# Second graph-attention phase: layer-norm moments of batches 2 to 7 moved from VectorE batch statistics to ScalarE accumulating activations

A Trainium2 kernel in raw Bass, reviewed for correctness before it was run.

## The reference

~~~python
import numpy as np
import jax
import jax.numpy as jnp
def _softmax(x, axis=-1):
    return jax.nn.softmax(x, axis=axis)
def _gelu(x):
    return jax.nn.gelu(x, approximate=True)
def _silu(x):
    return jax.nn.silu(x)
def _sigmoid(x):
    return jax.nn.sigmoid(x)
def _layernorm(x, axis=-1, eps=1e-05):
    m = jnp.mean(x, axis=axis, keepdims=True)
    v = jnp.var(x, axis=axis, keepdims=True)
    return (x - m) / jnp.sqrt(v + eps)
def _scatter_add(tgt, idx, src, axis=0):
    return tgt.at[idx].add(src)
def _segment_sum(src, seg, n):
    return jax.ops.segment_sum(src, seg, n)
kernel_name = 'mk_adj_ffn_d2_adj_r2_04e87b'
def setup_inputs(seed: int=0):
    np.random.seed(seed)
    _w = jnp.asarray
    def _rec_inputs():
        import jax
        import jax.numpy as jnp
        _gk = jax.random.key(seed)
        x = -0.0005207 + 1.001 * jax.random.normal(jax.random.fold_in(_gk, 1), (8, 1024, 128), jnp.float32)
        _a = jax.random.bernoulli(jax.random.fold_in(_gk, 2), 0.0078125, (8, 1024, 1024))
        adj = _a.astype(jnp.int32)
        return (x, adj)
    x, adj = _rec_inputs()
    def _L0_gnn_setup():
        import jax, jax.numpy as jnp
        import numpy as np
        B, N, F = (4, 1024, 128)
        NEG = -9000000000000000.0
        key = jax.random.key(seed)
        k1, k2, k3, k4 = jax.random.split(key, 4)
        x = jax.random.normal(k1, (B, N, F), dtype=jnp.float32)
        adj = jax.random.randint(k2, (B, N, N), 0, 2, dtype=jnp.int32)
        W = jax.random.normal(k3, (F, F), dtype=jnp.float32) * 0.07
        a = jax.random.normal(k4, (2 * F, 1), dtype=jnp.float32) * 0.07
        return {'x': x, 'adj': adj, 'W': W, 'a': a}
    _L0_gnn_all = _L0_gnn_setup()
    _L0_gnn_in = {k: v for k, v in _L0_gnn_all.items() if k in ('W', 'a')}
    del _L0_gnn_all
    def _L0_ffn_setup():
        import jax, jax.numpy as jnp
        import numpy as np
        E = 8
        K = 2
        D = 128
        H = 256
        DOUT = 128
        EPS = 1e-05
        key = jax.random.key(seed)
        ks = jax.random.split(key, 9)
        s = 0.02
        return {'x': jax.random.normal(ks[0], (4, 4096, D), jnp.float32), 'gamma': 1.0 + 0.05 * jax.random.normal(ks[1], (D,), jnp.float32), 'beta': 0.05 * jax.random.normal(ks[2], (D,), jnp.float32), 'Wr': 0.01 * jax.random.normal(ks[3], (D, E), jnp.float32), 'br': jnp.zeros((E,), jnp.float32), 'W1': s * jax.random.normal(ks[4], (E, D, H), jnp.float32), 'b1': s * jax.random.normal(ks[5], (E, H), jnp.float32), 'W2': s * jax.random.normal(ks[6], (E, H, DOUT), jnp.float32), 'b2': s * jax.random.normal(ks[7], (E, DOUT), jnp.float32)}
    _L0_ffn_all = _L0_ffn_setup()
    _L0_ffn_in = {k: v for k, v in _L0_ffn_all.items() if k in ('gamma', 'beta', 'Wr', 'br', 'W1', 'b1', 'W2', 'b2')}
    del _L0_ffn_all
    def _L1_gnn_setup():
        import jax, jax.numpy as jnp
        import numpy as np
        B, N, D_IN, D_OUT, H = (8, 512, 128, 128, 8)
        HD = D_OUT // H
        ALPHA = 0.2
        key = jax.random.key(seed)
        k1, k2, k3, k4 = jax.random.split(key, 4)
        h = jax.random.normal(k1, (B, N, D_IN), dtype=jnp.float32)
        adj_mask = jax.random.randint(k2, (B, N, N), 0, 2, dtype=jnp.int64)
        idx = jnp.arange(N)
        adj_mask = adj_mask.at[:, idx, idx].set(1)
        lim_W = float(np.sqrt(6.0 / (D_IN + D_OUT)))
        W = jax.random.uniform(k3, (D_IN, D_OUT), minval=-lim_W, maxval=lim_W, dtype=jnp.float32)
        lim_a = float(np.sqrt(6.0 / (2 * HD + 1)))
        a = jax.random.uniform(k4, (2 * HD,), minval=-lim_a, maxval=lim_a, dtype=jnp.float32)
        return {'h': h, 'adj_mask': adj_mask, 'W': W, 'a': a}
    _L1_gnn_all = _L1_gnn_setup()
    _L1_gnn_in = {k: v for k, v in _L1_gnn_all.items() if k in ('W', 'a')}
    del _L1_gnn_all
    def _L1_ffn_setup():
        import jax, jax.numpy as jnp
        import numpy as np
        TOP_K = 2
        LN_EPS = 1e-05
        key = jax.random.key(seed)
        ks = jax.random.split(key, 8)
        B, S, D, E, H = (16, 512, 128, 8, 512)
        x = jax.random.normal(ks[0], (B, S, D), dtype=jnp.float32)
        Wr = jax.random.normal(ks[1], (D, E), dtype=jnp.float32) * 0.1
        br = jnp.zeros((E,), dtype=jnp.float32)
        ln_g = jnp.ones((E, D), dtype=jnp.float32)
        ln_b = jnp.zeros((E, D), dtype=jnp.float32)
        W1 = jax.random.normal(ks[2], (E, D, H), dtype=jnp.float32) * (1.0 / np.sqrt(D))
        b1 = jnp.zeros((E, H), dtype=jnp.float32)
        W2 = jax.random.normal(ks[3], (E, H, D), dtype=jnp.float32) * (1.0 / np.sqrt(H))
        b2 = jnp.zeros((E, D), dtype=jnp.float32)
        return {'x': x, 'Wr': Wr, 'br': br, 'ln_g': ln_g, 'ln_b': ln_b, 'W1': W1, 'b1': b1, 'W2': W2, 'b2': b2}
    _L1_ffn_all = _L1_ffn_setup()
    _L1_ffn_in = {k: v for k, v in _L1_ffn_all.items() if k in ('Wr', 'br', 'ln_g', 'ln_b', 'W1', 'b1', 'W2', 'b2')}
    del _L1_ffn_all
    return {'x': x, 'adj': adj, 'L0_gnn_W': _L0_gnn_in['W'], 'L0_gnn_a': _L0_gnn_in['a'], 'L0_ffn_gamma': _L0_ffn_in['gamma'], 'L0_ffn_beta': _L0_ffn_in['beta'], 'L0_ffn_Wr': _L0_ffn_in['Wr'], 'L0_ffn_br': _L0_ffn_in['br'], 'L0_ffn_W1': _L0_ffn_in['W1'], 'L0_ffn_b1': _L0_ffn_in['b1'], 'L0_ffn_W2': _L0_ffn_in['W2'], 'L0_ffn_b2': _L0_ffn_in['b2'], 'L1_gnn_W': _L1_gnn_in['W'], 'L1_gnn_a': _L1_gnn_in['a'], 'L1_ffn_Wr': _L1_ffn_in['Wr'], 'L1_ffn_br': _L1_ffn_in['br'], 'L1_ffn_ln_g': _L1_ffn_in['ln_g'], 'L1_ffn_ln_b': _L1_ffn_in['ln_b'], 'L1_ffn_W1': _L1_ffn_in['W1'], 'L1_ffn_b1': _L1_ffn_in['b1'], 'L1_ffn_W2': _L1_ffn_in['W2'], 'L1_ffn_b2': _L1_ffn_in['b2']}
def reference(x, adj, L0_gnn_W, L0_gnn_a, L0_ffn_gamma, L0_ffn_beta, L0_ffn_Wr, L0_ffn_br, L0_ffn_W1, L0_ffn_b1, L0_ffn_W2, L0_ffn_b2, L1_gnn_W, L1_gnn_a, L1_ffn_Wr, L1_ffn_br, L1_ffn_ln_g, L1_ffn_ln_b, L1_ffn_W1, L1_ffn_b1, L1_ffn_W2, L1_ffn_b2):
    import jax
    import jax.numpy as jnp
    def _L0_gnn_ref(x, adj, W, a):
        import jax, jax.numpy as jnp
        import numpy as np
        B, N, F = (4, 1024, 128)
        NEG = -9000000000000000.0
        h = jnp.einsum('bnf,fg->bng', x, W)
        f_src = h @ a[:F, 0]
        f_dst = h @ a[F:, 0]
        e = jax.nn.relu(f_src[:, :, None] + f_dst[:, None, :])
        att = jnp.where(adj > 0, e, NEG)
        att = jax.nn.softmax(att, axis=2)
        h_prime = jnp.einsum('bnm,bmf->bnf', att, h)
        return jax.nn.elu(h_prime)
    def _L0_ffn_ref(x, gamma, beta, Wr, br, W1, b1, W2, b2):
        import jax, jax.numpy as jnp
        import numpy as np
        E = 8
        K = 2
        D = 128
        H = 256
        DOUT = 128
        EPS = 1e-05
        mu = jnp.mean(x, axis=-1, keepdims=True)
        var = jnp.mean(jnp.square(x - mu), axis=-1, keepdims=True)
        xn = (x - mu) * jax.lax.rsqrt(var + EPS) * gamma + beta
        logits = jnp.einsum('bsd,de->bse', xn, Wr) + br
        top_vals, top_idx = jax.lax.top_k(logits, K)
        w = jax.nn.softmax(top_vals, axis=-1)
        w_full = jnp.einsum('bsk,bske->bse', w, jax.nn.one_hot(top_idx, E, dtype=w.dtype))
        y = jnp.zeros(x.shape[:-1] + (DOUT,), x.dtype)
        for e in range(E):
            h = jax.nn.gelu(jnp.einsum('bsd,dh->bsh', xn, W1[e]) + b1[e], approximate=False)
            y_e = jnp.einsum('bsh,hd->bsd', h, W2[e]) + b2[e]
            y = y + y_e * w_full[..., e, None]
        return y
    def _L1_gnn_ref(h, adj_mask, W, a):
        import jax, jax.numpy as jnp
        import numpy as np
        B, N, D_IN, D_OUT, H = (8, 512, 128, 128, 8)
        HD = D_OUT // H
        ALPHA = 0.2
        b, n, _ = h.shape
        Wh = (h @ W).reshape(b, n, H, HD).transpose(0, 2, 1, 3)
        a1, a2 = (a[:HD], a[HD:])
        e1 = jnp.einsum('bhnd,d->bhn', Wh, a1)
        e2 = jnp.einsum('bhnd,d->bhn', Wh, a2)
        e = e1[:, :, :, None] + e2[:, :, None, :]
        mask = adj_mask[:, None, :, :] == 0
        e = jnp.where(mask, -jnp.inf, e)
        e = jnp.where(e >= 0, e, ALPHA * e)
        attn = jax.nn.softmax(e, axis=-1)
        h_prime = jnp.einsum('bhij,bhjd->bhid', attn, Wh)
        return h_prime.transpose(0, 2, 1, 3).reshape(b, n, D_OUT)
    def _L1_ffn_ref(x, Wr, br, ln_g, ln_b, W1, b1, W2, b2):
        import jax, jax.numpy as jnp
        import numpy as np
        TOP_K = 2
        LN_EPS = 1e-05
        B, S, D = x.shape
        N = B * S
        xt = x.reshape(N, D)
        logits = xt @ Wr + br
        probs = jax.nn.softmax(logits, axis=-1)
        top_p, top_idx = jax.lax.top_k(probs, TOP_K)
        weights = top_p / top_p.sum(axis=-1, keepdims=True)
        mu = xt.mean(axis=-1, keepdims=True)
        var = ((xt - mu) ** 2).mean(axis=-1, keepdims=True)
        xn = (xt - mu) * jax.lax.rsqrt(var + LN_EPS)
        xe = xn[None, :, :] * ln_g[:, None, :] + ln_b[:, None, :]
        h = jax.nn.gelu(jnp.einsum('end,edh->enh', xe, W1) + b1[:, None, :], approximate=False)
        y = jnp.einsum('enh,ehd->end', h, W2) + b2[:, None, :]
        y_tok = jnp.transpose(y, (1, 0, 2))
        sel = jnp.take_along_axis(y_tok, top_idx[:, :, None], axis=1)
        out = (weights[:, :, None] * sel).sum(axis=1)
        return out.reshape(B, S, D)
    x = x + _L0_gnn_ref(_layernorm(x, axis=-1), adj, L0_gnn_W, L0_gnn_a)
    x = x + _L0_ffn_ref(_layernorm(x, axis=-1), L0_ffn_gamma, L0_ffn_beta, L0_ffn_Wr, L0_ffn_br, L0_ffn_W1, L0_ffn_b1, L0_ffn_W2, L0_ffn_b2)
    x = x + _L1_gnn_ref(_layernorm(x, axis=-1), adj, L1_gnn_W, L1_gnn_a)
    x = x + _L1_ffn_ref(_layernorm(x, axis=-1), L1_ffn_Wr, L1_ffn_br, L1_ffn_ln_g, L1_ffn_ln_b, L1_ffn_W1, L1_ffn_b1, L1_ffn_W2, L1_ffn_b2)
    return x
_drawn_inputs = setup_inputs
def setup_inputs(seed=0):
    import zlib
    import numpy as np
    out = dict(_drawn_inputs(seed))
    spreads = {'L0_ffn_br': (0.0, 0.1),
     'L1_ffn_br': (0.0, 0.1),
     'L1_ffn_ln_g': (1.0, 0.2),
     'L1_ffn_ln_b': (0.0, 0.1),
     'L1_ffn_b1': (0.0, 0.1),
     'L1_ffn_b2': (0.0, 0.1)}
    factors = {'L0_ffn_gamma': 4.993, 'L0_ffn_beta': 3.989, 'L0_ffn_b1': 3.936}
    for name, (base, spread) in spreads.items():
        noise = np.random.default_rng([zlib.crc32(name.encode()), seed]).standard_normal(out[name].shape)
        drawn = base * np.exp(spread * noise) if base else spread * noise
        out[name] = jnp.asarray(drawn.astype(out[name].dtype))
    for name, factor in factors.items():
        out[name] = (out[name] * factor).astype(out[name].dtype)
    return out
~~~

## The kernel before

This version passed the check below.

Parts that the change does not touch are left out, as marked.

~~~python
import concourse.bass as bass
from concourse import mybir
from contextlib import ExitStack
P = 128
B, N, D = 8, 1024, 128
NT = N // P
HALF = N // 2
EPS = 1e-5
FP32, FP32R, BF16 = mybir.dt.float32, mybir.dt.float32r, mybir.dt.bfloat16
FP8, I32, U32 = mybir.dt.float8e4, mybir.dt.int32, mybir.dt.uint32
ALU = mybir.AluOpType
ACT = mybir.ActivationFunctionType
AX = mybir.AxisListType
def wait(eng, s, v):
    if not isinstance(v, int) or v > 0:
        eng.wait_ge(s, v)
def hold(eng, *waits):
    for s, v in waits:
        wait(eng, s, v)
    eng.nop(nofuse=True)
RW = 144
TB = 256
TT = TB // P
NB = B * N * 2 // TB + 7
ES = B * N + TB
DUMMY = 8 * ES
ROWS = DUMMY + TB
SKIP = 1 << 20
E = 8
NR = 12
EXW = 256 // P + 2 + D
MOST = B * N // TB
# ... lines 33 to 35 left out
def router(nc, sb, sem, K, L, px, Wr, br, W1, b1, W2, b2, gamma, beta, RB, ex, padt, G, over, tb):
    last = L == 1
    H = W1.shape[2]
    HB = H // P
    EX = HB + 2 + D
    x_sb, ident, tab = K["x"], K["ident"], K["tab"]
    rows_d, pk_d = K["xs_dram"], K["pk_dram"][L]
    S = lambda n: sem(f"r{L}_{n}")
    T = lambda n, s, d: sb(f"r{L}_{n}", s, d)
# ... lines 45 to 349 left out
def phase_blocks(nc, sb, pb, sem, K, L, Wr, br, W1, b1, W2, b2, gamma, beta):
    H = W1.shape[2]
    HB = H // P
    EX = HB + 2 + D
    NM = NB * HB
    AHEAD, SKEW, GS, XB, WB, YB, TR = 3, 3, 6, 16, 8, 6, 4
# ... lines 356 to 358 left out
    S = lambda n: sem(f"f{L}_{n}")
    T = lambda n, s, d: sb(f"f{L}_{n}", s, d)
# ... lines 361 to 382 left out
    with nc.Block() as block:
        @block.sync
        def _(sp):
# ... lines 386 to 398 left out
            for b in range(B if last else 0):
                wait(sp, s_add, 2 * (b - 1))
                sp.dma_start(yb[:, b % 2, :, :, :], y_d[b * N:(b + 1) * N, :, :].rearrange("(t p) k d -> p t k d", p=P)).then_inc(s_yl[b % 2], 16)
                if b:
                    sp.wait_ge(s_add, 2 * b)
                    sp.dma_start(K["out"][:, (b - 1) * NT:b * NT, :], x_sb[:, (b - 1) * NT:b * NT, :]).then_inc(s_out, 16)
            if last:
                sp.wait_ge(s_add, 2 * B)
                sp.dma_start(K["out"][:, (B - 1) * NT:B * NT, :], x_sb[:, (B - 1) * NT:B * NT, :]).then_inc(s_out, 16)
                sp.wait_ge(s_out, 16 * B)
        @block.gpsimd
        def _(pool):
            for i in range(NB):
                pool.wait_ge(s_ysc, i + 1)
                for r in range(TT):
                    pool.indirect_dma_start(y_d.rearrange("n k d -> (n k) d"), bass.IndirectOffsetOnAxis(ap=Xb[:, i % XB, r, D:D + 1].bitcast(U32), axis=0),
                                            ys[:, i % YB, r, :], None, bounds_check=2 * B * N - 1, oob_is_err=False).then_inc(s_ys[i % YB], 16)
        @block.vector
        def _(dve):
# ... lines 418 to 442 left out
            for b in range(B if last else 0):
                dve.wait_ge(s_yl[b % 2], 16 * (b // 2 + 1))
                xb = x_sb[:, b * NT:(b + 1) * NT, :]
                dve.tensor_tensor(xb, xb, yb[:, b % 2, :, 0, :], ALU.add).then_inc(s_add, 1)
                dve.wait_ge(s_add, 2 * b + 1)
                dve.tensor_tensor(xb, xb, yb[:, b % 2, :, 1, :], ALU.add).then_inc(s_add, 1)
        @block.tensor
        def _(pe):
            def transpose_block(i):
                pe.wait_ge(s_X[i % XB], 16 * (i // XB + 1))
                wait(pe, s_XT, 2 * (i - 1))
                for r in range(TT):
                    ins = pe.transpose(xps[i % 2][:, r * P:(r + 1) * P], Xb[:, i % XB, r, 0:D], ident[:, :])
                ins.then_inc(s_xp, 1)
            def hidden(m):
                i, k = m // HB, m % HB
# ... lines 459 to 484 left out
        def _(act):
            def split_x(i):
                act.wait_ge(s_xp, i + 1)
                act.wait_ge(s_W[i % WB], 16 * (i // WB + 1))
                scale, bias = ex[:, i % WB, HB:HB + 1], ex[:, i % WB, HB + 1:HB + 2]
                wait(act, s_h, (i - TR + 1) * HB)
                act.activation(XTh[:, i % TR, :], xps[i % 2][:, :], ACT.Identity, scale=scale, bias=bias).then_inc(s_XT, 1)
                wait(act, s_XTl, i - 1)
                act.activation(XTf[:, i % 2, :], xps[i % 2][:, :], ACT.Identity, scale=scale, bias=bias).then_inc(s_XT, 1)
            def split_w(i):
                act.wait_ge(s_W[i % WB], 16 * (i // WB + 1))
                wait(act, s_h, (i - TR + 1) * HB)
                act.activation(w1h[:, i % TR, :], w1[:, i % WB, :], ACT.Copy).then_inc(s_wh, 1)
            for i in range(AHEAD):
                split_w(i)
                split_x(i)
            for m in range(NM):
                i, k = m // HB, m % HB
                act.wait_ge(s_h, m + 1)
                wait(act, s_y, m - GS + 1)
                act.activation(g[:, m % GS, :], hps[m % 4][:, :], ACT.Gelu, bias=ex[:, i % WB, k:k + 1]).then_inc(s_g, 1)
                if k == 0 and i + AHEAD < NB:
                    split_x(i + AHEAD)
                if k == HB // 2 and i + AHEAD < NB:
                    split_w(i + AHEAD)
def phase_gat0(nc, sb, pb, sem, K, x_dram, adj, W, a, layer, matrices):
# ... lines 511 to 517 left out
    V = sb("V", [P, 2, NT, D + 1], FP32)
# ... lines 519 to 529 left out
    F = sb("F", [P, 2, NT], FP32)
    Wext = sb("Wext", [P, D + 2], FP32)
    WT = sb("WT", [P, D], FP32)
# ... lines 533 to 546 left out
    HG = [(0, 3), (3, 3), (6, 2)]
    out = [pb(f"attout{i}", [P, 512], FP32) for i in range(3)]
    CE = D + 2
    scratch = raw[:, :, :].rearrange("p t j -> p (t j)").bitcast(FP32)
    R = router(nc, sb, sem, K, 0, sbc, *layer, RB=2,
               ex=att[:, :, :, :].rearrange("p s t d -> p (s t d)")[:, 0:E * EXW].rearrange("p (e w) -> p e w", w=EXW),
               padt=scratch[:, 0:TT * RW].rearrange("p (r w) -> p r w", w=RW),
               G=scratch[:, N:N + 2 * NB * (E - 1)].rearrange("p (k n e) -> p k n e", k=2, e=E - 1),
# ... lines 555 to 575 left out
    LAST, END = B - 1, B
# ... lines 577 to 579 left out
    with nc.Block() as block:
        @block.sync
        def _(sp):
            def load(c):
                for t in range(NT):
                    wait(sp, s_clip, (c - 1) * NT + t + 1)
                    sp.dma_start(raw[:, t, :], adj_v[bass.ds(c, 1), t, :, :].rearrange("o p j -> (o p) j")).then_inc(s_raw[t], 16)
            sp.dma_start(x_sb[:, 0:NT, :], x_v[:, 0:NT, :]).then_inc(s_x0, 16)
            sp.dma_start(Wext[:, 0:D], W).then_inc(s_w, 16)
            sp.dma_start(a2[:, 0:1], a[0:D, :]).then_inc(s_w, 16)
            sp.dma_start(a2[:, 1:2], a[D:2 * D, :]).then_inc(s_w, 16)
            load(0)
            sp.dma_start(x_sb[:, NT:B * NT, :], x_v[:, NT:B * NT, :]).then_inc(s_xr, 16)
            R.sp_setup(sp)
            def pack(L):
# ... lines 595 to 618 left out
        def _(pool):
# ... lines 620 to 623 left out
            def deviation(c):
                pool.wait_ge(s_var, c + 1)
                pool.tensor_tensor(rstd[:, :, :], mv[:, :, 1:2], powc[:, :, :], ALU.pow).then_inc(s_rstd, 1)
            def step(b, r, q, done, work, prepare):
                if b == -1:
# ... lines 629 to 662 left out
        def _(dve):
# ... lines 664 to 670 left out
            def weights(b, s, hf):
# ... lines 672 to 675 left out
                ins.then_inc(s_Pt[hf], 1)
            def moments(c):
                xt = lambda t: x_sb[:, bass.ds(c * NT + t, 1), :].rearrange("p o d -> p (o d)")
                for t in range(NT):
# ... lines 680 to 682 left out
                for t in range(NT):
                    ins = dve.bn_aggr(mv[:, t, :], stats[:, t, :])
                ins.then_inc(s_m, 1)
                dve.wait_ge(s_m, c + 1)
                dve.tensor_scalar(mv[:, :, 1:2], mv[:, :, 1:2], EPS, None, ALU.add).then_inc(s_var, 1)
            def normalise(c):
                xt = lambda t: x_sb[:, bass.ds(c * NT + t, 1), :].rearrange("p o d -> p (o d)")
                dve.wait_ge(s_rstd, c + 1)
                wait(dve, s_xp, c * 2)
                for t in range(NT):
                    ins = dve.tensor_scalar(xl[:, t, :], xt(t), mv[:, t, 0:1], rstd[:, t, :], ALU.subtract, ALU.mult)
                    if t % 4 == 3:
                        ins.then_inc(s_xl, 1)
            def clip_adj(c, hf):
                for t in range(4 * hf, 4 * hf + 4):
# ... lines 698 to 700 left out
            def largest(c):
                dve.wait_ge(s_V, c * 3 + 3)
                dve.reduce_max(dmax[:, 0:1], dcol[:, :], AX.X).then_inc(s_dm, 1)
                dve.wait_ge(s_dm, c + 1)
                dve.tensor_scalar(diag[:, :], ident[:, :], dmax[:, 0:1], None, ALU.mult).then_inc(s_dg, 1)
                wait(dve, s_hs, c)
                dve.reduce_sum(vsum[:, :], V[:, c % 2, :, 0:D].rearrange("p t d -> p d t"), AX.X).then_inc(s_vs, 1)
            def collect_largest(c):
                dve.wait_ge(s_mx, c + 1)
                dve.reduce_max(dmax[:, 1:2], misc[:, 2 * P:3 * P], AX.X).then_inc(s_dM, 1)
                dve.wait_ge(s_dM, c + 1)
                dve.tensor_scalar(ndmax[:, :], dmax[:, 1:2], -1.0, None, ALU.mult).then_inc(s_nd, 1)
            def finish(b, s, g):
                t0, n = HG[g]
                d = out[g][:, 0:n * (D + 1)].rearrange("p (t c) -> p t c", c=D + 1)[:, :, D]
                dve.wait_ge(s_out, b * NT + t0 + n)
                dve.tensor_scalar(lone[:, t0:t0 + n], d, 0.0, None, ALU.is_equal).then_inc(s_den, 1)
                dve.wait_ge(s_den, b * 6 + 2 * g + 1)
                dve.scalar_tensor_tensor(den[:, t0:t0 + n], lone[:, t0:t0 + n], float(N), d, ALU.mult, ALU.add).then_inc(s_den, 1)
# ... lines 720 to 723 left out
            def update(b, s):
# ... lines 725 to 730 left out
                dve.wait_ge(s_full, b + 1)
                dve.tensor_scalar(neg[:, :, :], att[:, s, :, :], 0.0, None, ALU.min).then_inc(s_neg, 1)
                xb = x_sb[:, bass.ds(b * NT, NT), :].rearrange("p t d -> p (t d)")
                dve.scalar_tensor_tensor(xb, att[:, s, :, :].rearrange("p t d -> p (t d)"), 0.0, xb, ALU.max, ALU.add).then_inc(s_up, 1)
# ... lines 735 to 806 left out
        def _(pe):
# ... lines 808 to 828 left out
            def project(c, f, part):
                if part < 2:
                    g = part
                    if g == 0:
                        wait(pe, s_hsum, c)
                        wait(pe, s_dM, c)
                    pe.wait_ge(s_xl, c * 2 + g + 1)
                    wait(pe, s_xT, c * 2 + g)
                    for t in range(4):
                        ins = pe.transpose(misc[:, t * P:(t + 1) * P], xl[:, g * 4 + t, :], ident[:, :])
                    ins.then_inc(s_xp, 1)
                elif part < 5:
                    g = part - 2
                    t0, n = HG[g]
                    pe.wait_ge(s_xT, c * 2 + 2)
                    wait(pe, s_V, c * 3 + g)
                    for t in range(n):
                        ins = pe.matmul(misc[:, t * CE:(t + 1) * CE], xT[:, (t0 + t) * P:(t0 + t + 1) * P], Wext[:, :], start=True, stop=True)
                    ins.then_inc(s_hp, 1)
                elif part == 5:
                    wait(pe, s_u, c * 3)
# ... lines 850 to 854 left out
                    for hf in range(2):
                        pe.matmul(sbc[hf][:, :], Wsrc[:, :], xT[:, hf * HALF:(hf + 1) * HALF], start=True, stop=True).then_inc(s_sbc, 1)
                else:
                    pe.wait_ge(s_vs, c + 1)
# ... lines 859 to 900 left out
        def _(act):
# ... lines 902 to 909 left out
            def evacuate_xT(c, g):
                act.wait_ge(s_xp, c * 2 + g + 1)
                wait(act, s_sbc, c * 2)
                act.activation(xT[:, g * 512:(g + 1) * 512], misc[:, :], ACT.Copy).then_inc(s_xT, 1)
            def values(c, f, g):
                t0, n = HG[g]
                act.wait_ge(s_hp, c * 3 + g + 1)
                hv = misc[:, 0:n * CE].rearrange("p (t c) -> p t c", c=CE)
                act.activation(V[:, f, t0:t0 + n, 0:D], hv[:, :, 0:D], ACT.Copy)
                act.activation(dcol[:, t0:t0 + n], hv[:, :, D + 1], ACT.Copy).then_inc(s_V, 1)
            def total(c, f):
                act.wait_ge(s_hs, c + 1)
                wait(act, s_full, c - 1)
                act.activation(hsum[:, f, :], misc[:, 0:D], ACT.Copy).then_inc(s_hsum, 1)
            def factors(c, f):
                act.wait_ge(s_dM, c + 1)
                wait(act, s_Pt[1], c - 1)
                for hf in range(2):
                    act.wait_ge(s_sbc, c * 2 + hf + 1)
                    act.activation(u[:, f, hf * HALF:(hf + 1) * HALF], sbc[hf][:, :], ACT.Relu, bias=dmax[:, 1:2]).then_inc(s_u, 1)
                act.wait_ge(s_u, c * 3 + 2)
                act.activation(u[:, f, :], u[:, f, :], ACT.Exp, scale=-1.0).then_inc(s_u, 1)
                act.wait_ge(s_nd, c + 1)
                act.wait_ge(s_u, c * 3 + 3)
                act.activation(F[:, f, :], dcol[:, :], ACT.Exp, bias=ndmax[:, :]).then_inc(s_F, 1)
            def scale(b, s, g):
                t0, n = HG[g]
# ... lines 937 to 941 left out
                for t in range(t0, t0 + n):
                    c0 = (t - t0) * (D + 1)
                    act.activation(att[:, s, t, :], out[g][:, c0:c0 + D], ACT.Copy, scale=rden[:, t:t + 1]).then_inc(s_att, 1)
            def negative(b):
                act.wait_ge(s_neg, b)
# ... lines 947 to 995 left out
                    if t == 6 and prepare:
                        total(b + 1, 1 - s)
            steps(step)
def phase_gat1(nc, sb, pb, sem, K, W, a, layer):
    NH, HD, ALPHA = 8, D // 8, 0.2
    C = HD + 1
    ONE = 0x38383838
    STEEP = 1e20
    BY_DVE = (2, 2, 2, 1) * (NH // 4)
    E2, E1R = slice(0, NH), slice(32, 32 + NH)
    x_sb, ident = K["x"], K["ident"]
    mask_dram = K["mask_dram"]
    S = lambda n: sem(f"g1_{n}")
    T = lambda n, s, d: sb(f"g1_{n}", s, d)
    mask = T("mask", [P, 2, NT, N], FP8)
    near = T("near", [P, 3, NT, N], FP8)
    s_row = T("s_row", [P, 3, N], FP32)
    e1T = T("e1T", [32 + NH, N], FP32)
    rows_dram = K["rows_dram"]
    xl = T("xl", [P, NT, D], FP32)
    xT = T("xT", [P, 2, N], FP32)
    stats = T("stats", [P, NT, 6], FP32)
    mv = T("mv", [P, B * NT, 2], FP32)
    rstd = T("rstd", [P, B * NT], FP32)
    powc = T("powc", [P, NT], FP32)
    y_d = K["y_dram"]
    yb = near[:, 1:3, :, :].rearrange("p s t n -> p (s t n)").bitcast(FP32).rearrange("p (s t k d) -> p s t k d", s=2, k=2, d=D)
    Wext = T("Wext", [P, D + 2 * NH], FP32)
    ab = T("ab", [P, 2 * HD], FP32)
    We = T("We", [P, 32 + NH], FP32)
    ones8 = T("ones8", [NH, P], FP32)
    largest2 = T("largest2", [NH, 1], FP32)
    diag2 = T("diag2", [NH, NH], FP32)
    hV = T("hV", [P, NT, D + 2 * NH], FP32)
    nd = T("nd", [P, 2, NT, NH], FP32)
    steep = T("steep", [P, 2, NT, NH], FP32)
    dmax = T("dmax", [P, NH], FP32)
    zz = T("zz", [P, 4, NT, NH], FP32)
    wtmp = zz[:, :, :, :].rearrange("p k t h -> p (k t h)").rearrange("p (k d) -> p k d", d=D)
    FF = T("FF", [P, 2, NT, NH], FP32)
    EE = T("EE", [P, 2, 2, NT, NH], FP32)
    g32 = T("g32", [P, NT, NH, 2 * C], FP32)
    G = T("G", [P, 2, NT, NH, 3, 2 * C], BF16)
    Af = T("Af", [P, 2, NT, NH, C], FP32)
    Bf = T("Bf", [P, 2, NT, NH, 2 * C], FP32)
    t1 = T("t1", [P, NT, NH, C], FP32)
    t2 = T("t2", [P, NT, NH, C], FP32)
    rden = T("rden", [P, NT, NH, 1], FP32)
    misc = pb("g1_misc", [P, 512], FP32)
    e1_ps = pb("g1_e1_ps", [P, 2, 512], FP32)
    ap = pb("g1_ap", [P, 512], FP32)
    bp = [pb(f"g1_bp{i}", [P, 2, 512], FP32) for i in range(2)]
    HG = [(0, 3), (3, 3), (6, 2)]
    CE = D + 2 * NH
    MX = e1_ps[:, 0, 0:NH]
    early = G[:, :, :, :, :, :].rearrange("p s t h k c -> p (s t h k c)").bitcast(FP32)
    late = Bf[:, :, :, :, :].rearrange("p s t h c -> p (s t h c)")
    EX = layer[2].shape[2] // P + 2 + D
    R = router(nc, sb, sem, K, 1, [e1_ps[:, 0, :], e1_ps[:, 1, :]], *layer, RB=2,
               ex=early[:, 0:E * EX].rearrange("p (e w) -> p e w", w=EX),
               padt=late[:, 0:TT * RW].rearrange("p (r w) -> p r w", w=RW),
               G=late[:, N:N + 2 * NB * (E - 1)].rearrange("p (k n e) -> p k n e", k=2, e=E - 1),
               over=late[:, 2 * N:2 * N + E * MOST].rearrange("p (e m) -> p e m", m=MOST),
               tb=late[:, 3 * N:3 * N + 5 * NB].rearrange("p (k n) -> p k n", n=NB))
    s_c, s_w, s_ws, s_mask = S("c"), S("w"), S("ws"), S("mask")
    s_add, s_st, s_m, s_var, s_rstd, s_xl, s_xp, s_xT, s_hp, s_hV = (S(n) for n in "add st m var rstd xl xp xT hp hV".split())
    s_yl = [S(f"yl{i}") for i in range(2)]
    s_lo, s_dg, s_mx, s_dM, s_nd, s_zf, s_zd, s_z, s_F, s_E, s_we = (S(n) for n in "lo dg mx dM nd zf zd z F E we".split())
    s_gv, s_g32, s_hi, s_rem, s_mid, s_G = (S(n) for n in "gv g32 hi rem mid G".split())
    s_row_ready = [S(f"row{i}") for i in range(3)]
    s_e1p, s_e1, s_e1st, s_cmp, s_cmpA, s_near, s_bp, s_Bf, s_ap, s_Af = (S(n) for n in "e1p e1 e1st cmp cmpA near bp Bf ap Af".split())
    s_prod, s_sum, s_rden, s_on, s_x = (S(n) for n in "prod sum rden on x".split())
    E1, LARGEST, BROADCAST, EVAC_E1 = 1, 4, 5, 7
    NORM, TRANSPOSE, EVAC_XT, PROJECT, EVAC_H, STEEPNESS, EXPONENTS, FACTORS, SCALED, HIGH, MIDDLE, REMAINDER, LOW = \
        4, (6, 8), (13, 15), (0, 2, 4), (3, 5, 7), 7, 8, 13, 10, 15, 17, 13, 15
    def combine(eng, b, s):
        eng.wait_ge(s_Bf, (b + 1) * 2 * NH)
        eng.wait_ge(s_Af, (b + 1) * NT)
        eng.wait_ge(s_E, (b + 1) * 2)
        wait(eng, s_x, b)
        eb = lambda k: EE[:, s, k, :, :].unsqueeze(3).to_broadcast([P, NT, NH, C])
        eng.tensor_tensor(t1[:, :, :, :], Bf[:, s, :, :, 0:C], eb(0), ALU.mult).then_inc(s_prod, 1)
        eng.tensor_tensor(t2[:, :, :, :], Af[:, s, :, :, :], Bf[:, s, :, :, C:2 * C], ALU.subtract).then_inc(s_prod, 1)
        eng.wait_ge(s_prod, b * 3 + 2)
        eng.tensor_tensor(t2[:, :, :, :], t2[:, :, :, :], eb(1), ALU.mult).then_inc(s_prod, 1)
        eng.wait_ge(s_prod, b * 3 + 3)
        eng.tensor_tensor(t1[:, :, :, :], t1[:, :, :, :], t2[:, :, :, :], ALU.add).then_inc(s_sum, 1)
# ... lines 1083 to 1093 left out
    LAST, END = B - 1, B
# ... lines 1095 to 1098 left out
    with nc.Block() as block:
        @block.sync
        def _(sp):
            def load_outputs(b):
                wait(sp, s_add, 2 * (b - 1))
                sp.dma_start(yb[:, b % 2, :, :, :], y_d[b * N:(b + 1) * N, :, :].rearrange("(t p) k d -> p t k d", p=P)).then_inc(s_yl[b % 2], 16)
            load_outputs(0)
# ... lines 1106 to 1144 left out
        def _(pool):
# ... lines 1146 to 1148 left out
            def deviation(c):
                pool.wait_ge(s_var, c + 1)
                pool.tensor_tensor(rstd[:, c * NT:(c + 1) * NT], mv[:, c * NT:(c + 1) * NT, 1], powc[:, :], ALU.pow).then_inc(s_rstd, 1)
            def step(b, r, q, done, work, prepare):
                s = b % 2
# ... lines 1154 to 1186 left out
        @block.vector
        def _(dve):
            dve.wait_ge(s_w, 32)
            for k in range(2):
                dve.tensor_tensor(wtmp[:, k, :].rearrange("p (h d) -> p h d", d=HD), Wext[:, 0:D].rearrange("p (h d) -> p h d", d=HD),
                                  ab[:, k * HD:(k + 1) * HD].unsqueeze(1).to_broadcast([P, NH, HD]), ALU.mult).then_inc(s_ws, 1)
            dve.wait_ge(s_ws, 2)
            for k in range(2):
                dve.reduce_sum(Wext[:, D + k * NH:D + (k + 1) * NH], wtmp[:, k, :].rearrange("p (h d) -> p h d", d=HD), AX.X).then_inc(s_ws, 1)
            dve.memset(We[:, :], 0.0).then_inc(s_we, 1)
            dve.wait_ge(s_ws, 4)
            dve.wait_ge(s_we, 1)
            dve.tensor_copy(We[:, E2], Wext[:, D + NH:CE]).then_inc(s_we, 1)
            dve.tensor_copy(We[:, E1R], Wext[:, D:D + NH]).then_inc(s_we, 1)
            def add_outputs(c):
                xb = x_sb[:, c * NT:(c + 1) * NT, :]
                dve.wait_ge(s_yl[c % 2], 16 * (c // 2 + 1))
                dve.tensor_tensor(xb, xb, yb[:, c % 2, :, 0, :], ALU.add).then_inc(s_add, 1)
                dve.wait_ge(s_add, 2 * c + 1)
                dve.tensor_tensor(xb, xb, yb[:, c % 2, :, 1, :], ALU.add).then_inc(s_add, 1)
                dve.wait_ge(s_add, 2 * c + 2)
                for t in range(NT):
                    ins = dve.bn_stats(stats[:, t, :], x_sb[:, c * NT + t, :])
                ins.then_inc(s_st, 1)
                dve.wait_ge(s_st, c + 1)
                for t in range(NT):
                    ins = dve.bn_aggr(mv[:, c * NT + t, :], stats[:, t, :])
                ins.then_inc(s_m, 1)
                dve.wait_ge(s_m, c + 1)
                dve.tensor_scalar(mv[:, c * NT:(c + 1) * NT, 1], mv[:, c * NT:(c + 1) * NT, 1], EPS, None, ALU.add).then_inc(s_var, 1)
            def normalise_at(c, n):
                xt = lambda t: x_sb[:, bass.ds(c * NT + t, 1), :].rearrange("p o d -> p (o d)")
                if n == NORM:
                    dve.wait_ge(s_rstd, c + 1)
                    wait(dve, s_xp, c * 2)
                    for t in range(NT):
                        ins = dve.tensor_scalar(xl[:, t, :], xt(t), mv[:, c * NT + t, 0:1], rstd[:, c * NT + t:c * NT + t + 1], ALU.subtract, ALU.mult)
                        if t % 4 == 3:
                            ins.then_inc(s_xl, 1)
            def prepare_at(c, f, n):
                e1, e2 = hV[:, :, D:D + NH], hV[:, :, D + NH:CE]
                if n in EVAC_H:
                    g = EVAC_H.index(n)
                    t0, k = HG[g]
                    dve.wait_ge(s_hp, c * 3 + g + 1)
                    dve.tensor_copy(hV[:, t0:t0 + k, :], misc[:, 0:k * CE].rearrange("p (t c) -> p t c", c=CE)).then_inc(s_hV, 1)
                if n == LARGEST:
                    dve.wait_ge(s_e1p, c * 2 + 2)
                    dve.reduce_max(largest2[:, :], e1_ps[E2, :, :].rearrange("p g n -> p (g n)"), AX.X).then_inc(s_lo, 1)
                    dve.wait_ge(s_lo, c + 1)
                    wait(dve, s_mx, c)
                    dve.tensor_scalar(diag2[:, :], ident[E2, E2], largest2[:, :], None, ALU.mult).then_inc(s_dg, 1)
                if n == STEEPNESS:
                    dve.wait_ge(s_mx, c + 1)
                    dve.tensor_copy(dmax[:, :], MX).then_inc(s_dM, 1)
                    dve.wait_ge(s_hV, c * 3 + 3)
                    dve.tensor_scalar(nd[:, f, :, :], e2, -1.0, None, ALU.mult).then_inc(s_nd, 1)
                    dve.tensor_scalar(steep[:, f, :, :], e2, STEEP, None, ALU.mult).then_inc(s_nd, 1)
                if n == EXPONENTS:
                    dve.wait_ge(s_dM, c + 1)
# ... lines 1247 to 1251 left out
                    dve.wait_ge(s_zd, c * 3 + 1)
                    dve.tensor_scalar(zz[:, 2, :, :], zz[:, 1, :, :], ALPHA, None, ALU.mult).then_inc(s_zd, 1)
                    dve.wait_ge(s_zd, c * 3 + 2)
                    dve.tensor_tensor(zz[:, 3, :, :], zz[:, 1, :, :], zz[:, 2, :, :], ALU.max).then_inc(s_zd, 1)
# ... lines 1256 to 1291 left out
            def sum_parts(b, s, h):
                k = b * NH + h
                dve.wait_ge(s_bp, k + 1)
                dve.reduce_sum(Bf[:, s, :, h, :].rearrange("p (g t) c -> p g t c", g=2),
                               bp[h % 2][:, :, 0:4 * 6 * C].rearrange("p g (t s c) -> p g t c s", s=3, c=2 * C), AX.X).then_inc(s_Bf, 2)
                dve.wait_ge(s_ap, k + 1)
                dve.tensor_copy(Af[:, s, h, :, :], ap[:, 0:NH * C].rearrange("p (h c) -> p h c", c=C)).then_inc(s_Af, 1)
            def step(b, r, q, done, work, prepare):
# ... lines 1300 to 1303 left out
                    normalise_at(0, NORM)
                if b == 0:
                    R.dve_setup(dve)
                if b == END:
                    sum_parts(b - 1, 1 - s, NH - 1)
                    combine(dve, b - 1, 1 - s)
                    R.dve_choose(dve, B - 2)
                    dve.wait_ge(s_sum, b)
                    dve.reciprocal(rden[:, :, :, :], t1[:, :, :, HD:C]).then_inc(s_rden, 1)
                    add(dve, b - 1)
                    dve.wait_ge(s_x, B)
                    R.dve_statistics(dve, B - 1)
                    R.dve_place(dve, B - 2)
                    R.dve_shift(dve, B - 1)
                    R.dve_choose(dve, B - 1)
                    R.dve_place(dve, B - 1)
                for h in range(NH if b < END else 0):
                    if work:
                        compare(b, s, h)
                    if b == -1 and h < B - 2:
                        add_outputs(h + 2)
                    if prepare:
                        prepare_at(b + 1, 1 - s, 2 * h)
                    if work:
                        keep_neighbours(b, s, h)
                        if h:
                            sum_parts(b, s, h - 1)
                    if h == 0 and done:
                        sum_parts(b - 1, 1 - s, NH - 1)
                    if h == 0 and 0 <= r < B:
                        dve.wait_ge(s_x, r + 1)
                        R.dve_statistics(dve, r)
                    if h == 1 and 0 <= r < B:
                        R.dve_shift(dve, r)
                    if h == 3 and q >= 0:
                        R.dve_place(dve, q)
                    if h == 3 and done:
                        dve.wait_ge(s_sum, b)
                        dve.reciprocal(rden[:, :, :, :], t1[:, :, :, HD:C]).then_inc(s_rden, 1)
                    if h == 7 and 0 <= r < B:
                        R.dve_choose(dve, r)
                    if b == LAST:
                        if h == 0:
# ... lines 1347 to 1366 left out
        def _(pe):
# ... lines 1368 to 1370 left out
            def transpose_at(c, n):
                if n in TRANSPOSE:
                    g = TRANSPOSE.index(n)
                    if g == 0:
                        wait(pe, s_hV, c * 3)
                    pe.wait_ge(s_xl, c * 2 + g + 1)
                    wait(pe, s_xT, c * 2 + g)
                    for t in range(4):
                        ins = pe.transpose(misc[:, t * P:(t + 1) * P], xl[:, g * 4 + t, :], ident[:, :])
                    ins.then_inc(s_xp, 1)
            def prepare_at(c, f, n):
                if n == E1:
# ... lines 1383 to 1385 left out
                    wait(pe, R.s_pf, c - 3)
                    pe.wait_ge(s_xT, c * 2 + 2)
                    for g in range(2):
                        pe.matmul(e1_ps[0:32 + NH, g, :], We[:, :], xT[:, f, g * 512:(g + 1) * 512], start=True, stop=True).then_inc(s_e1p, 1)
                if n == BROADCAST:
                    pe.wait_ge(s_e1, c + 1)
                    pe.wait_ge(s_dg, c + 1)
                    pe.matmul(MX, ones8[:, :], diag2[:, :], start=True, stop=True).then_inc(s_mx, 1)
                if n in PROJECT:
                    g = PROJECT.index(n)
                    t0, k = HG[g]
                    if g == 0:
                        pe.wait_ge(s_xT, c * 2 + 2)
                    wait(pe, s_hV, c * 3 + g)
                    for t in range(k):
                        ins = pe.matmul(misc[:, t * CE:(t + 1) * CE], xT[:, f, (t0 + t) * P:(t0 + t + 1) * P], Wext[:, :], start=True, stop=True)
                    ins.then_inc(s_hp, 1)
            def step(b, r, q, done, work, prepare):
                s = b % 2
# ... lines 1405 to 1453 left out
                            R.pe_transpose(pe, B - 2, 0)
                            R.pe_transpose(pe, B - 2, 1)
                if b == END:
                    R.pe_logits(pe, B - 2)
                    R.pe_prefix(pe, B - 2)
                    R.pe_transpose(pe, B - 1, 0)
                    R.pe_transpose(pe, B - 1, 1)
                    R.pe_logits(pe, B - 1)
                    R.pe_prefix(pe, B - 1)
            steps(step)
        @block.scalar
        def _(act):
            def compare(b, s, h):
                k = b * NH + h
                waits = [(s_row_ready[k % 3], (k // 3 + 1) * 16), (s_bp, k - 2), (s_add, 2 * B if k in (1, 2) else 0)]
                if h == 0:
                    waits.append((s_nd, b * 2 + 2))
                hold(act, *waits)
                for j in range(BY_DVE[h], NT):
                    ins = act.activation(near[:, k % 3, j, :], s_row[:, k % 3, :], ACT.Relu, scale=STEEP, bias=steep[:, s, j, h:h + 1], saturate=False)
                ins.then_inc(s_cmpA, 1)
            def evacuate_at(c, f, n):
                if n in EVAC_XT:
                    g = EVAC_XT.index(n)
                    act.wait_ge(s_xp, c * 2 + g + 1)
                    wait(act, s_e1p, (c - 1) * 2)
                    act.activation(xT[:, f, g * 512:(g + 1) * 512], misc[:, :], ACT.Copy).then_inc(s_xT, 1)
            def prepare_at(c, f, n):
                if n == EVAC_E1:
                    wait(act, s_e1st, c * 16)
                    act.wait_ge(s_e1p, c * 2 + 2)
                    act.activation(e1T[E1R, :], e1_ps[E1R, :, :].rearrange("p g n -> p (g n)"), ACT.Copy).then_inc(s_e1, 1)
                if n == FACTORS:
                    act.wait_ge(s_zf, c + 1)
                    wait(act, s_g32, c * 2)
                    wait(act, s_gv, c * 2)
                    act.activation(FF[:, 0, :, :], zz[:, 0, :, :], ACT.Exp, bias=K["lift"][:, :]).then_inc(s_F, 1)
                    act.activation(FF[:, 1, :, :], zz[:, 0, :, :], ACT.Exp, bias=K["lift"][:, :], scale=ALPHA).then_inc(s_F, 1)
                    act.wait_ge(s_z, c * 2 + 2)
                    wait(act, s_sum, c - 1)
                    for k in range(2):
                        act.activation(EE[:, f, k, :, :], zz[:, 1 + k, :, :], ACT.Exp).then_inc(s_E, 1)
                if n == HIGH:
                    act.wait_ge(s_g32, c * 2 + 2)
                    act.wait_ge(s_gv, c * 2 + 2)
                    wait(act, s_bp, (c - 1) * NH)
                    wait(act, s_ap, (c - 1) * NH)
                    if c == 0:
                        act.wait_ge(R.s_exd, 16)
                    act.activation(G[:, f, :, :, 0, :], g32[:, :, :, :], ACT.Copy).then_inc(s_hi, 1)
                if n == MIDDLE:
                    act.wait_ge(s_rem, c + 1)
                    act.activation(G[:, f, :, :, 1, :], g32[:, :, :, :], ACT.Copy).then_inc(s_mid, 1)
            def step(b, r, q, done, work, prepare):
                s = b % 2
                if b == -1:
                    for n in EVAC_XT:
                        evacuate_at(0, 0, n)
                if b == 1:
                    act.wait_ge(R.s_k, 2)
                for h in range(NH):
                    if work:
                        compare(b, s, h)
                    if h == 0 and b > 0 and work:
                        prepare_at(b, s, MIDDLE)
                    if prepare:
                        prepare_at(b + 1, 1 - s, 2 * h + 1)
                    if more(b):
                        evacuate_at(b + 2, s, 2 * h + 1)
                    if h == 1 and q >= 0:
                        R.act_prefix(act, q)
                    if h == 3 and 0 <= r < B:
                        R.act_normalise(act, r)
                    if h == 5 and 0 <= r < B:
                        R.act_evacuate(act, r, 0)
                        R.act_evacuate(act, r, 1)
                    if h == 6 and 0 <= r < B:
                        R.act_copy(act, r)
                    if h == 7 and 0 <= r < B:
                        R.act_logits(act, r)
                    if b == LAST:
                        if h == 3:
                            R.act_normalise(act, B - 3)
# ... lines 1537 to 1560 left out
def build(nc, A, out, stop=9):
    outer = ExitStack()
    with outer:
        sem = lambda n: outer.enter_context(nc.semaphore(n))
        keep = lambda n, s, d: outer.enter_context(nc.sbuf_tensor(n, s, d))
        K = dict(x=keep("x_sb", [P, B * NT, D], FP32), mask_dram=nc.dram_tensor("mask_dram", (B, P, NT, N // 4), I32, kind="Internal").ap(),
                 ident=keep("ident", [P, P], FP32), identb=keep("identb", [P, P], BF16), lift=keep("lift", [P, 1], FP32))
        K["rows_dram"] = nc.dram_tensor("rows_dram", (B, 8, N), FP32, kind="Internal").ap()
        K["xs_dram"] = nc.dram_tensor("xs_dram", (ROWS, RW), FP32, kind="Internal").ap()
        K["y_dram"] = nc.dram_tensor("y_dram", (B * N, 2, D), FP32, kind="Internal").ap()
        K["pk_dram"] = [nc.dram_tensor(f"pk{L}_dram", (E, P, 2 * H + H // P + 2 + D), FP32, kind="Internal").ap() for L, H in ((0, 256), (1, 512))]
# ... lines 1572 to 1586 left out
        def phase(f, *args):
            with ExitStack() as ctx:
                sb = lambda n, s, d: ctx.enter_context(nc.sbuf_tensor(n, s, d))
                pb = lambda n, s, d: ctx.enter_context(nc.psum_tensor(n, s, d))
                own = []
                def own_sem(n):
                    own.append(nc.alloc_semaphore(name=n))
# ... lines 1594 to 1602 left out
def kernel(**inputs):
# ... lines 1604 to 1609 left out
    for name in inputs:
        v = _np.ascontiguousarray(inputs[name])
        arrays[f"in_{name}"] = v
        args[name] = nc.dram_tensor(f"in_{name}", v.shape, _mybir.dt.from_np(v.dtype), kind="ExternalInput").ap()
    out = nc.dram_tensor("out_0", (8, 1024, 128), _mybir.dt.float32, kind="ExternalOutput").ap()
# ... lines 1615 to 1618 left out
~~~

## The change

The opening step of `phase_gat1` adds the expert outputs to the residual for all eight batches and takes layer-norm statistics of each, which loads VectorE. The change keeps `bn_stats`/`bn_aggr` for batches 0 and 1. For batches 2 to 7, ScalarE sums each row with a `Copy` and then the squared deviations with a `Square`, both through `accum_out`. VectorE is left with three small scaling operations per batch, interleaved so that the two engines hand each batch back and forth. The unwanted elementwise results go to a PSUM bank that is idle until attention starts.

~~~diff
--- before.py
+++ after.py
@@ -1013,9 +1013,11 @@
     e1T = T("e1T", [32 + NH, N], FP32)
     rows_dram = K["rows_dram"]
     xl = T("xl", [P, NT, D], FP32)
     xT = T("xT", [P, 2, N], FP32)
+    BY_ACT = range(2, B)
     stats = T("stats", [P, NT, 6], FP32)
+    sums = T("sums", [P, 2, NT], FP32)
     mv = T("mv", [P, B * NT, 2], FP32)
     rstd = T("rstd", [P, B * NT], FP32)
     powc = T("powc", [P, NT], FP32)
     y_d = K["y_dram"]
@@ -1047,8 +1049,9 @@
     bp = [pb(f"g1_bp{i}", [P, 2, 512], FP32) for i in range(2)]
     HG = [(0, 3), (3, 3), (6, 2)]
     CE = D + 2 * NH
     MX = e1_ps[:, 0, 0:NH]
+    scrap = bp[0][:, 0, 0:D]
     early = G[:, :, :, :, :, :].rearrange("p s t h k c -> p (s t h k c)").bitcast(FP32)
     late = Bf[:, :, :, :, :].rearrange("p s t h c -> p (s t h c)")
     EX = layer[2].shape[2] // P + 2 + D
     R = router(nc, sb, sem, K, 1, [e1_ps[:, 0, :], e1_ps[:, 1, :]], *layer, RB=2,
@@ -1057,9 +1060,9 @@
                G=late[:, N:N + 2 * NB * (E - 1)].rearrange("p (k n e) -> p k n e", k=2, e=E - 1),
                over=late[:, 2 * N:2 * N + E * MOST].rearrange("p (e m) -> p e m", m=MOST),
                tb=late[:, 3 * N:3 * N + 5 * NB].rearrange("p (k n) -> p k n", n=NB))
     s_c, s_w, s_ws, s_mask = S("c"), S("w"), S("ws"), S("mask")
-    s_add, s_st, s_m, s_var, s_rstd, s_xl, s_xp, s_xT, s_hp, s_hV = (S(n) for n in "add st m var rstd xl xp xT hp hV".split())
+    s_add, s_s1, s_mean, s_s2, s_st, s_m, s_var, s_rstd, s_xl, s_xp, s_xT, s_hp, s_hV = (S(n) for n in "add s1 mean s2 st m var rstd xl xp xT hp hV".split())
     s_yl = [S(f"yl{i}") for i in range(2)]
     s_lo, s_dg, s_mx, s_dM, s_nd, s_zf, s_zd, s_z, s_F, s_E, s_we = (S(n) for n in "lo dg mx dM nd zf zd z F E we".split())
     s_gv, s_g32, s_hi, s_rem, s_mid, s_G = (S(n) for n in "gv g32 hi rem mid G".split())
     s_row_ready = [S(f"row{i}") for i in range(3)]
@@ -1204,8 +1207,10 @@
                 dve.tensor_tensor(xb, xb, yb[:, c % 2, :, 0, :], ALU.add).then_inc(s_add, 1)
                 dve.wait_ge(s_add, 2 * c + 1)
                 dve.tensor_tensor(xb, xb, yb[:, c % 2, :, 1, :], ALU.add).then_inc(s_add, 1)
                 dve.wait_ge(s_add, 2 * c + 2)
+                if c in BY_ACT:
+                    return
                 for t in range(NT):
                     ins = dve.bn_stats(stats[:, t, :], x_sb[:, c * NT + t, :])
                 ins.then_inc(s_st, 1)
                 dve.wait_ge(s_st, c + 1)
@@ -1213,8 +1218,17 @@
                     ins = dve.bn_aggr(mv[:, c * NT + t, :], stats[:, t, :])
                 ins.then_inc(s_m, 1)
                 dve.wait_ge(s_m, c + 1)
                 dve.tensor_scalar(mv[:, c * NT:(c + 1) * NT, 1], mv[:, c * NT:(c + 1) * NT, 1], EPS, None, ALU.add).then_inc(s_var, 1)
+            def mean(c):
+                k = c - BY_ACT[0]
+                dve.wait_ge(s_s1, k + 1)
+                dve.tensor_scalar(mv[:, c * NT:(c + 1) * NT, 0], sums[:, 0, :], 1.0 / D, None, ALU.mult).then_inc(s_m, 1)
+                dve.tensor_scalar(sums[:, 0, :], sums[:, 0, :], -1.0 / D, None, ALU.mult).then_inc(s_mean, 1)
+            def variance(c):
+                k = c - BY_ACT[0]
+                dve.wait_ge(s_s2, k + 1)
+                dve.tensor_scalar(mv[:, c * NT:(c + 1) * NT, 1], sums[:, 1, :], 1.0 / D, EPS, ALU.mult, ALU.add).then_inc(s_var, 1)
             def normalise_at(c, n):
                 xt = lambda t: x_sb[:, bass.ds(c * NT + t, 1), :].rearrange("p o d -> p (o d)")
                 if n == NORM:
                     dve.wait_ge(s_rstd, c + 1)
@@ -1321,8 +1335,14 @@
                     if work:
                         compare(b, s, h)
                     if b == -1 and h < B - 2:
                         add_outputs(h + 2)
+                    if b == -1 and 1 <= h < B - 1:
+                        if h > 1:
+                            variance(h)
+                        mean(h + 1)
+                    if b == -1 and h == B - 1:
+                        variance(h)
                     if prepare:
                         prepare_at(b + 1, 1 - s, 2 * h)
                     if work:
                         keep_neighbours(b, s, h)
@@ -1471,8 +1491,20 @@
                 hold(act, *waits)
                 for j in range(BY_DVE[h], NT):
                     ins = act.activation(near[:, k % 3, j, :], s_row[:, k % 3, :], ACT.Relu, scale=STEEP, bias=steep[:, s, j, h:h + 1], saturate=False)
                 ins.then_inc(s_cmpA, 1)
+            def moments(c):
+                k = c - BY_ACT[0]
+                xt = lambda t: x_sb[:, c * NT + t, :]
+                act.wait_ge(s_add, 2 * c + 2)
+                wait(act, s_var, c)
+                for t in range(NT):
+                    ins = act.activation(scrap, xt(t), ACT.Copy, accum_out=sums[:, 0, t:t + 1])
+                ins.then_inc(s_s1, 1)
+                act.wait_ge(s_mean, k + 1)
+                for t in range(NT):
+                    ins = act.activation(scrap, xt(t), ACT.Square, bias=sums[:, 0, t:t + 1], accum_out=sums[:, 1, t:t + 1])
+                ins.then_inc(s_s2, 1)
             def evacuate_at(c, f, n):
                 if n in EVAC_XT:
                     g = EVAC_XT.index(n)
                     act.wait_ge(s_xp, c * 2 + g + 1)
@@ -1511,8 +1543,10 @@
                         evacuate_at(0, 0, n)
                 if b == 1:
                     act.wait_ge(R.s_k, 2)
                 for h in range(NH):
+                    if b == -1 and h in BY_ACT:
+                        moments(h)
                     if work:
                         compare(b, s, h)
                     if h == 0 and b > 0 and work:
                         prepare_at(b, s, MIDDLE)
~~~

## The check

The check is the build for the chip, then a run in the instruction-level simulator with its race detector on. The run must end, and the outputs must be finite and agree with the reference within bounds. The ways it can end:

A. it passes
B. a data race: two accesses to the same memory (SBUF, PSUM or DRAM) that nothing orders, a PSUM bank conflict among them
C. a semaphore race: a wait that different increments can meet, or an increment or clear that is not ordered with a wait and can change what the wait sees
D. deadlock or hang: instructions wait on each other for ever, whether the build finds the cycle, the simulator stops, or the run times out
E. NaN or inf turns up in an output or on the way
F. wrong values: finite, but they differ from the reference by more than the check allows
G. a read of memory that was never written or still holds another tile's data, or an access out of bounds
H. the build refuses the kernel: no space, an operand or instruction that the hardware rules do not allow, or a check of the builder such as low-precision accumulation
I. the chip stops the program with an error

## The review, before the run

**Mutual waiting between ScalarE and VectorE (highest risk).** In step -1 VectorE runs `add_outputs(h + 2)` for h = 0..5, then `variance(h)` for h = 2..7 and `mean(h + 1)` for h = 1..6. ScalarE runs `moments(h)` for h = 2..7.
- ScalarE `moments(2)` needs `s_add` ≥ 6 (VectorE h=0) and `s_var` ≥ 2 (batches 0 and 1). It then needs `s_mean` ≥ 1, from `mean(2)` at VectorE h=1.
- In general `moments(c)` needs `variance(c-1)` and `mean(c)`. Both stand at VectorE h = c-1, in that order and ahead of that trip's `prepare_at`. The matching `add_outputs(c)` is at h = c-2.
- VectorE `mean(7)` at h=6 needs ScalarE past h=6, so past FACTORS and `evacuate_at(1, …, 13)`. The visible inputs of these come earlier: EXPONENTS at n=8, EVAC_H up to n=7, NORM at n=4.
- PE BROADCAST (n=5) needs `s_e1` from ScalarE h=3. That follows `moments(3)`, which needs only VectorE h≤2 before LARGEST.
- HIGH at ScalarE h=7 follows `moments(7)`, whose last input is `mean(7)` at VectorE h=6. A VectorE wait on HIGH at n=13 is therefore reached after `mean(7)`.

The visible chain has no cycle.

**Pool.** `deviation(c)` waits `s_var` ≥ c+1, and `variance(7)` now stands at VectorE h=7 instead of inside `add_outputs(7)` at h=5. Pool's step is not shown. If Pool runs `deviation(7)` before work that HIGH needs (`s_gv` or `s_g32`), and VectorE waits for HIGH at n=13, the loop closes. This place deserves the least trust. The staggering of `mean(h + 1)` suggests such cycles were considered.

**Counts.** `s_s1`, `s_mean` and `s_s2` each rise six times and are awaited as k+1 with k = 0..5. `s_var` still reaches 8, one per batch, all from VectorE. `s_st` now stops at 2, and its visible waits are only for c = 0, 1. `s_m` still rises once per batch from one engine. No semaphore gains a second incrementing engine.

**`sums`.** ScalarE writes row 0; VectorE reads it after `dve.wait_ge(s_s1, k + 1)` and negates it in place. ScalarE reads it as bias after `act.wait_ge(s_mean, k + 1)`. The next batch overwrites both rows only after `wait(act, s_var, c)`, which covers `variance(c-1)`. In `mean`, the first operation reads what the second overwrites: a read before a write in order on one engine.

**`scrap`.** `bp[0][:, 0, 0:D]` is fp32, so the PSUM write rule holds. It is never read. Sixteen ScalarE writes per batch hit the same bytes with no wait between them within either loop of eight. The Trainium skill's PSUM page calls the ScalarE queue strict FIFO, so these writes should stay in order. The earlier code does wait between `memset(We…)` and the copies into `We`, so a detector that objects to this remains possible. PE's first use of `bp[0]` needs batch 0's `G`. HIGH writes part of that after `moments(7)` in ScalarE order, so PE is ordered behind the last scrap write. No other visible user touches that bank in step -1.

**`x_sb` and `mv`.** ScalarE reads batch c after `s_add` ≥ 2c+2. `normalise_at` reads the mean and `rstd` after `s_rstd`, which follows `s_var`, which follows `mean(c)` on VectorE. Both orders hold.

**Shapes and space.** `sums[:, 0, :]` and `mv[:, …, 0]` are both [P, 8]. The bias is [P, 1] fp32. The added SBUF is 64 bytes per partition, with three more semaphores.

**Numerics.** The mean is the sum over 128. The deviation is `Square(x + (-sum/128))`. The variance is that sum over 128, plus EPS. This matches the reference in fp32. The Trainium skill's activation-table page has the accumulator output add fp32 results along the free dimension, which is what is needed.

Chances: A 0.55, B 0.14, C 0.02, D 0.21, E 0.01, F 0.02, G 0.01, H 0.03, I 0.01.

Forecast: A.

## The result

The version failed with a data race.

~~~text
RaceCondition: Single-core race (core 0)
WRITE(g1_bp0) without proper synchronization with prior op WRITE(g1_bp0) which is Activation instruction #766, but this WRITE is only synchronized with Activation instructions through #764.
Prior Instruction I-21035 : ACT Activation wait:S[g1_var]>=2 out=[dt.float32@g1_bp0_set:[[1024, 128], [1, 128]], dt.float32@g1_sums_set:[[16, 128], [1, 1]]] in=[dt.float32@x_sb_set+2048:[[8192, 128], [1, 128]], 0, 1, 0] func=ActivationFunctionType.Copy 
Current Instruction I-21036 : ACT Activation out=[dt.float32@g1_bp0_set:[[1024, 128], [1, 128]], dt.float32@g1_sums_set+1:[[16, 128], [1, 1]]] in=[dt.float32@x_sb_set+2176:[[8192, 128], [1, 128]], 0, 1, 0] func=ActivationFunctionType.Copy 
~~~

## The repair

A later version passed the same check. Against the failing version:

~~~diff
--- before.py
+++ after.py
@@ -1044,19 +1044,19 @@
     t2 = T("t2", [P, NT, NH, C], FP32)
     rden = T("rden", [P, NT, NH, 1], FP32)
     misc = pb("g1_misc", [P, 512], FP32)
     e1_ps = pb("g1_e1_ps", [P, 2, 512], FP32)
     ap = pb("g1_ap", [P, 512], FP32)
     bp = [pb(f"g1_bp{i}", [P, 2, 512], FP32) for i in range(2)]
     HG = [(0, 3), (3, 3), (6, 2)]
     CE = D + 2 * NH
     MX = e1_ps[:, 0, 0:NH]
-    scrap = bp[0][:, 0, 0:D]
+    scraps = [p[:, :, :].rearrange("p g (t d) -> p (g t) d", d=D) for p in bp]
     early = G[:, :, :, :, :, :].rearrange("p s t h k c -> p (s t h k c)").bitcast(FP32)
     late = Bf[:, :, :, :, :].rearrange("p s t h c -> p (s t h c)")
     EX = layer[2].shape[2] // P + 2 + D
     R = router(nc, sb, sem, K, 1, [e1_ps[:, 0, :], e1_ps[:, 1, :]], *layer, RB=2,
                ex=early[:, 0:E * EX].rearrange("p (e w) -> p e w", w=EX),
                padt=late[:, 0:TT * RW].rearrange("p (r w) -> p r w", w=RW),
                G=late[:, N:N + 2 * NB * (E - 1)].rearrange("p (k n e) -> p k n e", k=2, e=E - 1),
                over=late[:, 2 * N:2 * N + E * MOST].rearrange("p (e m) -> p e m", m=MOST),
                tb=late[:, 3 * N:3 * N + 5 * NB].rearrange("p (k n) -> p k n", n=NB))
@@ -1492,23 +1492,23 @@
                 for j in range(BY_DVE[h], NT):
                     ins = act.activation(near[:, k % 3, j, :], s_row[:, k % 3, :], ACT.Relu, scale=STEEP, bias=steep[:, s, j, h:h + 1], saturate=False)
                 ins.then_inc(s_cmpA, 1)
             def moments(c):
                 k = c - BY_ACT[0]
                 xt = lambda t: x_sb[:, c * NT + t, :]
                 act.wait_ge(s_add, 2 * c + 2)
                 wait(act, s_var, c)
                 for t in range(NT):
-                    ins = act.activation(scrap, xt(t), ACT.Copy, accum_out=sums[:, 0, t:t + 1])
+                    ins = act.activation(scraps[0][:, t, :], xt(t), ACT.Copy, accum_out=sums[:, 0, t:t + 1])
                 ins.then_inc(s_s1, 1)
                 act.wait_ge(s_mean, k + 1)
                 for t in range(NT):
-                    ins = act.activation(scrap, xt(t), ACT.Square, bias=sums[:, 0, t:t + 1], accum_out=sums[:, 1, t:t + 1])
+                    ins = act.activation(scraps[1][:, t, :], xt(t), ACT.Square, bias=sums[:, 0, t:t + 1], accum_out=sums[:, 1, t:t + 1])
                 ins.then_inc(s_s2, 1)
             def evacuate_at(c, f, n):
                 if n in EVAC_XT:
                     g = EVAC_XT.index(n)
                     act.wait_ge(s_xp, c * 2 + g + 1)
                     wait(act, s_e1p, (c - 1) * 2)
                     act.activation(xT[:, f, g * 512:(g + 1) * 512], misc[:, :], ACT.Copy).then_inc(s_xT, 1)
             def prepare_at(c, f, n):
                 if n == EVAC_E1:
~~~

## Why

**The fault.** `scrap = bp[0][:, 0, 0:D]` names one block of 128 fp32 columns in one PSUM bank. In `moments`, all eight trips of the first loop write that same block:

`ins = act.activation(scrap, xt(t), ACT.Copy, accum_out=sums[:, 0, t:t + 1])`

Only the last of the eight carries an increment, `ins.then_inc(s_s1, 1)`. None of trips 1 to 7 waits for anything. Two consecutive trips therefore write the same bytes with only ScalarE's program order between them, and the detector does not take that as ordering between two writes.

**Tying the message to trips.** The prior instruction carries `wait:S[g1_var]>=2`. That comes from `wait(act, s_var, c)` with c = 2, the first value in `BY_ACT`. Its input offset, 2048, is (2·8 + 0)·128, so it is t = 0, and its sum goes to `g1_sums_set` with no offset. The current instruction reads at 2176 = 2048 + 128 and puts its sum at `+1`, so it is t = 1.

The accumulator outputs are in different columns. The outputs that meet are `g1_bp0_set`, identical in both lines. The waits passed so far cover ScalarE instructions through #764, and the prior write is #766. The check thus stops at the first pair that could fail.

By the same rule the `ACT.Square` loop has the same fault. Each pass has seven neighbouring pairs, so a batch has fourteen. The run ended before reaching the others.

The step from the last Copy to the first Square is ordered. `s_s1` releases `mean`, `mean` raises `s_mean`, and ScalarE waits `act.wait_ge(s_mean, k + 1)`. The step to the next batch is ordered through `s_s2`, `variance` and `wait(act, s_var, c)`.

**The repair.** `scraps` views each `bp` buffer, [P, 2, 512], as [P, 8, 128]: two banks of four blocks. `scraps[0][:, t, :]` and `scraps[1][:, t, :]` then give every trip of a pass its own block. A block is written again only in the next batch, after the waits above.

This removes the overlapping writes, so it cures what the detector reported. No semaphore or wait changes. The run shows that, for the detector, the existing increments on the last trip of each pass are enough to order the reuse from batch to batch.

The use of `bp[1]` for the squares looks unnecessary to this fault, because `s_mean` already orders the squares behind the copies. Keeping both passes in the eight blocks of `bp[0]` should also do (not run).

The staggering of `variance` and `mean` in VectorE's step, the in-place negation in `mean`, and the `sums` handshakes are untouched by the repair. They passed in the later version, so they played no part.

**Not settled.** The evidence does not show how many of the remaining pairs the detector would have listed.

## On a chip

Harm on a chip is unlikely from what is shown: no visible line reads `scrap`, the sums go to separate columns, and both writers are ScalarE. The Trainium skill's PSUM page describes that engine's queue as strict FIFO, and the bank collisions it lists are between two different engines or between TensorE row tiles. The faulty version was not run on a chip.

## The review in hindsight

The review found the very place and then gave it too little weight: "Sixteen ScalarE writes per batch hit the same bytes with no wait between them", followed by "so these writes should stay in order". It leaned on the order in which an engine takes instructions, which did not satisfy the detector here. It also noted that the buffer is never read, but the check compares writes with writes too.

The counter-example was in its own next sentence, which rightly granted that a detector might object. In the earlier code, `dve.wait_ge(s_we, 1)` stands between the `memset` of `We` and the copies into `We`, all on VectorE, and its only evident purpose is to order a write after a write. The other visible ScalarE loops agree: `near[:, k % 3, j, :]` gives each trip its own slice, and the two stores in `values` go to separate buffers, `V` and `dcol`. With that, B should have been the forecast and not 0.14.

The 0.21 for a deadlock, and the Pool chain named as least trusted, were mistaken: the same interleaving passed unchanged in the later version. The read before a write in `mean` was not reported: it passed unchanged in the later version.

## What to carry to other kernels

When a change adds a throw-away destination, such as the elementwise output of an accumulating activation, list its writers as for any other buffer. The race detector reported two writes by one engine to the same bytes with no semaphore wait between them, although no visible line reads the result. Give each trip of the loop its own block and check that a wait separates one round of reuse from the next; an increment on the last trip of a round was enough for the check here. A same-engine wait already in the kernel that orders only a write after a write is a hint of the rule the check applies.
